# PSUM bank placement of the folded context-projection product in the first layer, and the synchronisation of its readers

A Trainium2 kernel in raw Bass, reviewed for correctness before it was run.

## The reference

~~~python
import numpy as np
import jax
import jax.numpy as jnp
def _softmax(x, axis=-1):
    return jax.nn.softmax(x, axis=axis)
def _gelu(x):
    return jax.nn.gelu(x, approximate=True)
def _silu(x):
    return jax.nn.silu(x)
def _sigmoid(x):
    return jax.nn.sigmoid(x)
def _layernorm(x, axis=-1, eps=1e-05):
    m = jnp.mean(x, axis=axis, keepdims=True)
    v = jnp.var(x, axis=axis, keepdims=True)
    return (x - m) / jnp.sqrt(v + eps)
def _scatter_add(tgt, idx, src, axis=0):
    return tgt.at[idx].add(src)
def _segment_sum(src, seg, n):
    return jax.ops.segment_sum(src, seg, n)
kernel_name = 'mk_conv_seq_d2_conv_nchw512_r2_c64233'
def setup_inputs(seed: int=0):
    np.random.seed(seed)
    _w = jnp.asarray
    def _rec_inputs():
        import jax
        import jax.numpy as jnp
        _gk = jax.random.key(seed)
        x = -9.26e-05 + 0.9999 * jax.random.normal(jax.random.fold_in(_gk, 1), (8, 256, 48, 48), jnp.float32)
        return x
    x = _rec_inputs()
    def _L0_conv_setup():
        import jax, jax.numpy as jnp
        import numpy as np
        HEADS = 8
        def _conv1x1(x, W, b):
            return jnp.einsum('nchw,oc->nohw', x, W) + b[None, :, None, None]
        key = jax.random.key(seed)
        ks = jax.random.split(key, 5)
        n, c, h, w = (8, 256, 48, 48)
        kc, vc = (256, 256)
        s = 0.02
        return {'x': jax.random.normal(ks[0], (n, c, h, w), jnp.float32), 'Wk': jax.random.normal(ks[1], (kc, c), jnp.float32) * s, 'bk': jnp.zeros((kc,), jnp.float32), 'Wq': jax.random.normal(ks[2], (kc, c), jnp.float32) * s, 'bq': jnp.zeros((kc,), jnp.float32), 'Wv': jax.random.normal(ks[3], (vc, c), jnp.float32) * s, 'bv': jnp.zeros((vc,), jnp.float32), 'Wp': jax.random.normal(ks[4], (c, vc), jnp.float32) * s, 'bp': jnp.zeros((c,), jnp.float32)}
    _L0_conv_all = _L0_conv_setup()
    _L0_conv_in = {k: v for k, v in _L0_conv_all.items() if k in ('Wk', 'bk', 'Wq', 'bq', 'Wv', 'bv', 'Wp', 'bp')}
    del _L0_conv_all
    def _L1_conv_setup():
        import jax, jax.numpy as jnp
        import numpy as np
        DIM = 8
        HEADS = 32
        INNER = HEADS * DIM
        CIN = 256
        COUT = 256
        SCALE = 5
        G = 3 * HEADS
        EPS_ATT = 1e-15
        EPS_BN = 1e-05
        def _aggreg(qkv, w_dw, w_pw):
            y = jax.lax.conv_general_dilated(qkv, w_dw, window_strides=(1, 1), padding=[(2, 2), (2, 2)], dimension_numbers=('NCHW', 'OIHW', 'NCHW'), feature_group_count=3 * INNER)
            B, C, H, W = y.shape
            yg = y.reshape(B, G, DIM, H, W)
            out = jnp.einsum('gok,bgkhw->bgohw', w_pw, yg)
            return out.reshape(B, C, H, W)
        def _relu_linear_att(qkv):
            B, C, H, W = qkv.shape
            N = H * W
            qkv = qkv.astype(jnp.float32).reshape(B, -1, 3 * DIM, N)
            q = jax.nn.relu(qkv[:, :, :DIM])
            k = jax.nn.relu(qkv[:, :, DIM:2 * DIM])
            v = qkv[:, :, 2 * DIM:]
            v1 = jnp.concatenate([v, jnp.ones_like(v[:, :, :1])], axis=2)
            vk = jnp.einsum('bhdn,bhen->bhde', v1, k)
            out = jnp.einsum('bhde,bhen->bhdn', vk, q)
            out = out[:, :, :-1] / (out[:, :, -1:] + EPS_ATT)
            return out.reshape(B, -1, H, W)
        key = jax.random.key(seed)
        ks = jax.random.split(key, 7)
        B, H, W = (2, 64, 64)
        x = jax.random.normal(ks[0], (B, CIN, H, W), dtype=jnp.float32)
        w_qkv = jax.random.normal(ks[1], (3 * INNER, CIN), dtype=jnp.float32) * 0.02
        w_dw = jax.random.normal(ks[2], (3 * INNER, 1, SCALE, SCALE), dtype=jnp.float32) * 0.05
        w_pw = jax.random.normal(ks[3], (G, DIM, DIM), dtype=jnp.float32) * 0.1
        w_proj = jax.random.normal(ks[4], (COUT, 2 * INNER), dtype=jnp.float32) * 0.02
        bn_gamma = jnp.ones((COUT,), dtype=jnp.float32)
        bn_beta = jnp.zeros((COUT,), dtype=jnp.float32)
        return {'x': x, 'w_qkv': w_qkv, 'w_dw': w_dw, 'w_pw': w_pw, 'w_proj': w_proj, 'bn_gamma': bn_gamma, 'bn_beta': bn_beta}
    _L1_conv_all = _L1_conv_setup()
    _L1_conv_in = {k: v for k, v in _L1_conv_all.items() if k in ('w_qkv', 'w_dw', 'w_pw', 'w_proj', 'bn_gamma', 'bn_beta')}
    del _L1_conv_all
    return {'x': x, 'L0_conv_Wk': _L0_conv_in['Wk'], 'L0_conv_bk': _L0_conv_in['bk'], 'L0_conv_Wq': _L0_conv_in['Wq'], 'L0_conv_bq': _L0_conv_in['bq'], 'L0_conv_Wv': _L0_conv_in['Wv'], 'L0_conv_bv': _L0_conv_in['bv'], 'L0_conv_Wp': _L0_conv_in['Wp'], 'L0_conv_bp': _L0_conv_in['bp'], 'L1_conv_w_qkv': _L1_conv_in['w_qkv'], 'L1_conv_w_dw': _L1_conv_in['w_dw'], 'L1_conv_w_pw': _L1_conv_in['w_pw'], 'L1_conv_w_proj': _L1_conv_in['w_proj'], 'L1_conv_bn_gamma': _L1_conv_in['bn_gamma'], 'L1_conv_bn_beta': _L1_conv_in['bn_beta']}
def reference(x, L0_conv_Wk, L0_conv_bk, L0_conv_Wq, L0_conv_bq, L0_conv_Wv, L0_conv_bv, L0_conv_Wp, L0_conv_bp, L1_conv_w_qkv, L1_conv_w_dw, L1_conv_w_pw, L1_conv_w_proj, L1_conv_bn_gamma, L1_conv_bn_beta):
    import jax
    import jax.numpy as jnp
    def _L0_conv_ref(x, Wk, bk, Wq, bq, Wv, bv, Wp, bp):
        import jax, jax.numpy as jnp
        import numpy as np
        HEADS = 8
        def _conv1x1(x, W, b):
            return jnp.einsum('nchw,oc->nohw', x, W) + b[None, :, None, None]
        n, c, h, w = x.shape
        kc, vc = (Wk.shape[0], Wv.shape[0])
        hk, hv = (kc // HEADS, vc // HEADS)
        hw = h * w
        keys = _conv1x1(x, Wk, bk).reshape(n, HEADS, hk, hw)
        queries = _conv1x1(x, Wq, bq).reshape(n, HEADS, hk, hw)
        values = _conv1x1(x, Wv, bv).reshape(n, HEADS, hv, hw)
        keyS = jax.nn.softmax(keys, axis=3)
        queryS = jax.nn.softmax(queries, axis=2)
        context = jnp.einsum('nhkp,nhvp->nhkv', keyS, values)
        attended = jnp.einsum('nhkv,nhkp->nhvp', context, queryS)
        aggregated = attended.reshape(n, vc, h, w)
        out = _conv1x1(aggregated, Wp, bp) + x
        return out
    def _L1_conv_ref(x, w_qkv, w_dw, w_pw, w_proj, bn_gamma, bn_beta):
        import jax, jax.numpy as jnp
        import numpy as np
        DIM = 8
        HEADS = 32
        INNER = HEADS * DIM
        CIN = 256
        COUT = 256
        SCALE = 5
        G = 3 * HEADS
        EPS_ATT = 1e-15
        EPS_BN = 1e-05
        def _aggreg(qkv, w_dw, w_pw):
            y = jax.lax.conv_general_dilated(qkv, w_dw, window_strides=(1, 1), padding=[(2, 2), (2, 2)], dimension_numbers=('NCHW', 'OIHW', 'NCHW'), feature_group_count=3 * INNER)
            B, C, H, W = y.shape
            yg = y.reshape(B, G, DIM, H, W)
            out = jnp.einsum('gok,bgkhw->bgohw', w_pw, yg)
            return out.reshape(B, C, H, W)
        def _relu_linear_att(qkv):
            B, C, H, W = qkv.shape
            N = H * W
            qkv = qkv.astype(jnp.float32).reshape(B, -1, 3 * DIM, N)
            q = jax.nn.relu(qkv[:, :, :DIM])
            k = jax.nn.relu(qkv[:, :, DIM:2 * DIM])
            v = qkv[:, :, 2 * DIM:]
            v1 = jnp.concatenate([v, jnp.ones_like(v[:, :, :1])], axis=2)
            vk = jnp.einsum('bhdn,bhen->bhde', v1, k)
            out = jnp.einsum('bhde,bhen->bhdn', vk, q)
            out = out[:, :, :-1] / (out[:, :, -1:] + EPS_ATT)
            return out.reshape(B, -1, H, W)
        residual = x
        qkv = jnp.einsum('oc,bchw->bohw', w_qkv, x)
        qkv_ms = jnp.concatenate([qkv, _aggreg(qkv, w_dw, w_pw)], axis=1)
        out = _relu_linear_att(qkv_ms).astype(qkv_ms.dtype)
        out = jnp.einsum('oc,bchw->bohw', w_proj, out)
        mean = jnp.mean(out, axis=(0, 2, 3), keepdims=True)
        var = jnp.var(out, axis=(0, 2, 3), keepdims=True)
        out = (out - mean) * jax.lax.rsqrt(var + EPS_BN)
        out = out * bn_gamma[None, :, None, None] + bn_beta[None, :, None, None]
        return out + residual
    def _gn(v, G=32, eps=1e-05):
        B_, C_, H_, W_ = v.shape
        g = v.reshape(B_, G, C_ // G, H_, W_)
        m = jnp.mean(g, axis=(2, 3, 4), keepdims=True)
        s = jnp.var(g, axis=(2, 3, 4), keepdims=True)
        return ((g - m) / jnp.sqrt(s + eps)).reshape(v.shape)
    def _ln_c(v, eps=1e-06):
        m = jnp.mean(v, axis=1, keepdims=True)
        s = jnp.var(v, axis=1, keepdims=True)
        return (v - m) / jnp.sqrt(s + eps)
    def _ln_t(v, eps=1e-05):
        m = jnp.mean(v, axis=-1, keepdims=True)
        s = jnp.var(v, axis=-1, keepdims=True)
        return (v - m) / jnp.sqrt(s + eps)
    def _to_tokens(v):
        B_, C_, H_, W_ = v.shape
        return v.reshape(B_, C_, H_ * W_).transpose(0, 2, 1)
    def _from_tokens(t, like):
        B_, C_, H_, W_ = like.shape
        return t.transpose(0, 2, 1).reshape(B_, C_, H_, W_)
    x = _L0_conv_ref(x, L0_conv_Wk, L0_conv_bk, L0_conv_Wq, L0_conv_bq, L0_conv_Wv, L0_conv_bv, L0_conv_Wp, L0_conv_bp)
    x = _L1_conv_ref(x, L1_conv_w_qkv, L1_conv_w_dw, L1_conv_w_pw, L1_conv_w_proj, L1_conv_bn_gamma, L1_conv_bn_beta)
    return x
_drawn_inputs = setup_inputs
def setup_inputs(seed=0):
    import zlib
    import numpy as np
    out = dict(_drawn_inputs(seed))
    spreads = {'L0_conv_bk': (0.0, 0.8),
     'L0_conv_bq': (0.0, 0.8),
     'L0_conv_bv': (0.0, 0.1),
     'L0_conv_bp': (0.0, 0.1),
     'L1_conv_bn_gamma': (1.0, 0.2),
     'L1_conv_bn_beta': (0.0, 0.1)}
    factors = {'L0_conv_Wk': 8.0, 'L0_conv_Wq': 8.0}
    for name, (base, spread) in spreads.items():
        noise = np.random.default_rng([zlib.crc32(name.encode()), seed]).standard_normal(out[name].shape)
        drawn = base * np.exp(spread * noise) if base else spread * noise
        out[name] = jnp.asarray(drawn.astype(out[name].dtype))
    for name, factor in factors.items():
        out[name] = (out[name] * factor).astype(out[name].dtype)
    return out
~~~

## The kernel before

This version failed with a data race:

~~~text
PsumBankConflict: PSUM bank conflict (core 0): DVE READ(kx) and the earlier Activation READ(kx) both use PSUM bank 1, partitions 0-31, and nothing orders them: the earlier instruction is Activation instruction #45 and engine DVE is only synchronized with Activation instructions through #44. Two engines may not access one 2048-byte PSUM bank within the same 32-partition quadrant at the same time, reads included and whether or not their bytes overlap (here partitions 0-127 on Activation and 0-127 on DVE): the bank is one single-ported RAM per partition and the hardware does not arbitrate. On trn2 the NEFF runs to completion and NRT reports TRAINIUM_NC_ERROR_TYPE_PSUM_COLLISION (NRT_EXEC_COMPLETED_WITH_ERR, code 1004), a colliding read can return corrupted data and a colliding Activation or DVE write is mostly dropped; measured for every pairing of a PE write, an Activation read or write and a DVE read or write in one block, clean across quadrants and across banks. Order the two with a semaphore wait, or put them on different banks. (neuron-cc's scheduler fences such pairs, in a pass concourse does not run; Tile serializes the accesses to each PSUM bank.)
Prior Instruction I-4325 : ACT Activation out=[dt.float32r@mthi_set+256:[[512, 128], [1, 256]]] in=[dt.float32@kx_set+768:[[1024, 128], [1, 256]], 0, dt.float32@rk_set+1:[[2, 128], [1, 1]], 0] func=ActivationFunctionType.Copy  update:S[l0_mthi_ready]++1
[cut]
~~~

Parts that the change does not touch are left out, as marked.

~~~python
from contextlib import ExitStack
import concourse.bass as bass
from concourse import mybir
from concourse.alu_op_type import AluOpType as ALU
ACT = mybir.ActivationFunctionType
F32 = mybir.dt.float32
F32R = mybir.dt.float32r
AX = mybir.AxisListType
P = 128
NIMG, C, H, W = 8, 256, 48, 48
HW = H * W
CT = C // P
CHUNK = 8 * W
NCH = HW // CHUNK
HEADS0, HD0 = 8, 32
PAIR = 2 * P
NPAIR = HW // PAIR
DIM, SCALE5 = 8, 5
NU = 6
PARTS = (1, 2, 1, 2, 0, 0)
HALVES = (0, 0, 1, 1, 0, 1)
EPS_ATT, EPS_BN = 1e-15, 1e-5
NG = 8
PY, PX = H // 2, W // 4
PLANE = PY * PX
ROW = PX + 1
PADDED = (PY + 1) * ROW
COLUMNS = (2, 3, 0, 1)
NB = 16
HB = NB // 2
KROWS = 3
OUTS = DIM * NG
WINDOW = PY * ROW
DT, AG = -(-NG * PADDED // P), HW // (2 * P)
DG = -(-DT // 2)
QPAD = DT * P
PRODUCTS = ((0, 0, 0), (0, 1, 0), (2, 0, 1), (2, 1, 1))
SEG = (0, None, DG, 2 * DG)
NTR = 2 * DG
SPIN = HW // 2
SPINS = [[lane // 16 * 16 + 2 * k + lane % 2 for lane in range(32)] for k in range(DIM)]
# ... lines 42 to 53 left out
    pieces, first = [], 0
    for shape in shapes:
        size = 1
        for n in shape:
            size *= n
        names = "abc"[:len(shape)]
        pieces.append(array[:, first:first + size].rearrange(
            f"p ({' '.join(names)}) -> p {' '.join(names)}", **{k: n for k, n in zip(names, shape)}))
        first += size
    return pieces
def phase_l0(nc, dram, sem):
    with ExitStack() as ctx:
        def sb(name, shape, dtype=F32):
            return ctx.enter_context(nc.sbuf_tensor(name, shape, dtype))
        def ps(name, shape):
            return ctx.enter_context(nc.psum_tensor(name, shape, F32))
        xs = sb("xs", [P, 2, CT, HW])
        xhi = sb("xhi", [P, 2, CT, HW], F32R)
        xlo = sb("xlo", [P, 2, CT, HW], F32R)
        wkqv = sb("wkqv", [P, CT, 3 * C])
        whi = sb("whi", [P, CT, 3 * C], F32R)
        wlo = sb("wlo", [P, CT, 3 * C], F32R)
        wp = sb("wp", [P, CT, C])
        bqv = sb("bqv", [P, 2, C])
        bkp = sb("bkp", [P, 2, CT])
        ident = sb("ident0", [P, P])
        mask32 = sb("mask32", [P, P])
        keys = sb("keys", [P, CT, HW])
        nmax = sb("nmax", [P, CT])
        ksum = sb("ksum", [P, CT])
        rk = sb("rk", [P, CT])
        vT = sb("vT", [P, HW // P, C])
        ekT = sb("ekT", [P, 2, 2, C])
        ctxm = sb("ctxm", [P, CT, P])
        qs = sb("qs", [P, NPAIR, 2, HEADS0, HD0])
        qmx = sb("qmx", [P, 2, 2 * HEADS0])
        qsm = sb("qsm", [P, 2, 2 * HEADS0])
        qrc = sb("qrc", [P, 2, 2 * HEADS0])
        mthi = sb("mthi", [P, CT, C], F32R)
        mtlo = sb("mtlo", [P, CT, C], F32R)
        qnhi = sb("qnhi", [P, 2, CT, PAIR], F32R)
        qnlo = sb("qnlo", [P, 2, CT, PAIR], F32R)
        kx = ps("kx", [P, 2, 512])
        qv = ps("qv", [P, 4, 512])
        ep = ps("ep", [P, 2, 512])
        def ebank(n):
            return ep[:, n % 2, :].rearrange("p (t c) -> p t c", t=2)
        (w_in, wkqv_in, w_hi, w_lo, x_in0, x_in1, x_out0, x_out1, hi_ready, lo_ready, k_filled, k_freed, nmax_ready, exp_done,
         qv_filled, v_done, q_added, e_filled, e_freed, ctx_step, ctx_masked, rk_ready, m_filled, mthi_ready, mtlo_ready, qnlo_ready, q_maxed,
         q_shifted, q_exp, q_summed, q_recip, q_ready, x_filled, x1_done) = (
            sem(f"l0_{n}") for n in (
                "w_in wkqv_in w_hi w_lo x_in0 x_in1 x_out0 x_out1 hi_ready lo_ready k_filled k_freed nmax_ready exp_done "
                "qv_filled v_done q_added e_filled e_freed ctx_step ctx_masked rk_ready m_filled mthi_ready mtlo_ready qnlo_ready q_maxed "
                "q_shifted q_exp q_summed q_recip q_ready x_filled x1_done").split())
        x_in, x_out = (x_in0, x_in1), (x_out0, x_out1)
        NW = 5
        NE = 2 * NPAIR
        NK = CT * NCH
        PIECES = 4
        PIECE = HW // PIECES
        x_first = [sem(f"l0_x_first{s}") for s in range(PIECES)]
        def piece(array, par, s):
            return array[:, par, :, s * PIECE:(s + 1) * PIECE]
        def split_input(eng, par, it):
            eng.wait_ge(x_in[1 - par], (it + 1) * 16)
            return 1 - par
        block = ctx.enter_context(nc.Block())
        @block.sync
        def _(sp):
            sp.dma_start(wkqv[:], dram["wkqv"]).then_inc(wkqv_in, 16)
            for s in range(PIECES):
                sp.dma_start(piece(xs, 0, s), dram["x"][0][:, :, s * PIECE:(s + 1) * PIECE]).then_inc(x_first[s], 16)
            for dst, name in ((wp, "wp"), (bqv, "bqv"), (bkp, "bkp"), (ident, "ident"), (mask32, "mask32")):
                sp.dma_start(dst[:], dram[name]).then_inc(w_in, 16)
            sp.dma_start(xs[:, 1], dram["x"][1]).then_inc(x_in[1], 16)
            for it in range(0, NIMG // 2 - 1):
                for par in range(2):
                    written = settle(sp, (2 * it + par + 1) * NPAIR)
                    stored = settle(sp, (it + 1) * 16)
                    here = settle(sp, 2 * it + par)
                    there = settle(sp, 2 * it + par + 2)
                    sp.wait_ge(x1_done, written)
                    sp.dma_start(image_of(dram["x1"], here),
                                 xs[:, par]).then_inc(x_out[par], 16)
                    sp.wait_ge(x_out[par], stored)
                    sp.dma_start(xs[:, par], image_of(dram["x"], there)).then_inc(x_in[par], 16)
            for par in range(2):
                n = NIMG - 2 + par
                sp.wait_ge(x1_done, (n + 1) * NPAIR)
                sp.dma_start(dram["x1"][n], xs[:, par]).then_inc(x_out[par], 16)
            for par in range(2):
                sp.wait_ge(x_out[par], 16 * NIMG // 2)
        @block.tensor
        def _(pe):
            pe.wait_ge(w_hi, 1)
            pe.wait_ge(w_lo, 1)
            def product3(out, left, right, start, stop):
                (lhi, llo), (rhi, rlo) = left, right
                nc.tensor.matmul(out, lhi, rhi, start=start, stop=False, skip_group_check=True)
                nc.tensor.matmul(out, lhi, rlo, start=False, stop=False, skip_group_check=True)
                return nc.tensor.matmul(out, llo, rhi, start=False, stop=stop, skip_group_check=True)
            def image(n, par):
                def x_part(kc, first, size):
                    return tuple(x[:, par, kc, first:first + size] for x in (xhi, xlo))
                def w_part(kc, first, size):
                    return tuple(w[:, kc, first:first + size] for w in (whi, wlo))
                def key_group(g):
                    m, c = g // NCH, g % NCH
                    if n == 0 and m == 0:
                        pieces = -(-(c + 1) * CHUNK // PIECE)
                        pe.wait_ge(hi_ready, pieces)
                        pe.wait_ge(lo_ready, pieces)
                    if g < 2:
                        wait_count(pe, x1_done, n * NPAIR - 1 + g)
                    else:
                        pe.wait_ge(k_freed, n * NK + g - 1)
                    for kc in range(CT):
                        mm = product3(kx[:, (g + 1) % 2, :CHUNK], w_part(kc, m * P, P), x_part(kc, c * CHUNK, CHUNK),
                                      kc == 0, kc == CT - 1)
                    mm.then_inc(k_filled, 1)
                def token_major(g):
                    wait_count(pe, v_done, n * NPAIR + g - 1)
                    wait_count(pe, q_added, n * NPAIR + g - 1)
                    for t in range(2):
                        for kc in range(CT):
                            mm = product3(qv[:, 2 * (g % 2) + t, :], x_part(kc, (2 * g + t) * P, P),
                                          w_part(kc, C, 2 * C), kc == 0, kc == CT - 1)
                    mm.then_inc(qv_filled, 1)
                def turn_keys(g):
                    if g == 0:
                        pe.wait_ge(exp_done, (n + 1) * CT)
                    wait_count(pe, e_freed, n * NE + g - 1)
                    if g < 2:
                        wait_count(pe, qnlo_ready, n * NPAIR)
                    for t in range(2):
                        for h in range(CT):
                            mm = nc.tensor.transpose(ebank(g)[:, t, h * P:(h + 1) * P],
                                                     keys[:, h, (2 * g + t) * P:(2 * g + t + 1) * P], ident[:])
                    mm.then_inc(e_filled, 1)
                def context(g):
                    pe.wait_ge(e_freed, n * NE + g + 1)
                    pe.wait_ge(v_done, n * NPAIR + g + 1)
                    if g == 0:
                        pe.wait_ge(k_freed, (n + 1) * NK)
                    for t in range(2):
                        for h in range(CT):
                            mm = nc.tensor.matmul(kx[:, 0, h * P:(h + 1) * P],
                                                  vT[:, 2 * g + t, h * P:(h + 1) * P],
                                                  ekT[:, g % 2, t, h * P:(h + 1) * P],
                                                  start=(g == 0 and t == 0 and h == 0),
                                                  stop=(g == NPAIR - 1 and t == 1), skip_group_check=True)
                    mm.then_inc(ctx_step, 1)
                def turn_queries(g):
                    k = NPAIR + g
                    pe.wait_ge(q_ready, n * NPAIR + g + 1)
                    pe.wait_ge(e_freed, n * NE + k - 1)
                    if g >= 2:
                        pe.wait_ge(qnlo_ready, n * NPAIR + g - 1)
                    for t in range(2):
                        for h in range(CT):
                            src = qs[:, g, t, 4 * h:4 * h + 4, :].rearrange("p a b -> p (a b)")
                            mm = nc.tensor.transpose(ebank(k)[:, h, t * P:(t + 1) * P], src, ident[:])
                    mm.then_inc(e_filled, 1)
                def x1_group(g):
                    pe.wait_ge(e_freed, n * NE + NPAIR + g + 1)
                    pe.wait_ge(qnlo_ready, n * NPAIR + g + 1)
                    if g >= 2:
                        pe.wait_ge(x1_done, n * NPAIR + g - 1)
                    for kc in range(CT):
                        if g == 0:
                            pe.wait_ge(mthi_ready, n * CT + kc + 1)
                            pe.wait_ge(mtlo_ready, n * CT + kc + 1)
                        for m in range(CT):
                            mm = product3(kx[:, g % 2, m * PAIR:(m + 1) * PAIR],
                                          tuple(a[:, kc, m * P:(m + 1) * P] for a in (mthi, mtlo)),
                                          tuple(a[:, g % 2, kc, :] for a in (qnhi, qnlo)), kc == 0, kc == CT - 1)
                    mm.then_inc(x_filled, 1)
                if n:
                    pe.wait_ge(hi_ready, (n + 1) * PIECES)
                    pe.wait_ge(lo_ready, (n + 1) * PIECES)
                for g in range(NK):
                    key_group(g)
                if n == 0:
                    pe.wait_ge(w_in, 16 * NW)
                for g in range(NPAIR):
                    token_major(g)
                    if g >= 2:
                        turn_keys(g - 2)
                    if g >= 3:
                        context(g - 3)
                for g in range(NPAIR - 2, NPAIR):
                    turn_keys(g)
                    context(g - 1)
                turn_queries(0)
                context(NPAIR - 1)
                turn_queries(1)
                pe.wait_ge(ctx_masked, n + 1)
                for h in range(CT):
                    mm = nc.tensor.matmul(kx[:, 1, h * C:(h + 1) * C], ctxm[:, h], wp[:, h],
                                          start=True, stop=True, skip_group_check=True)
                mm.then_inc(m_filled, 1)
                for g in range(NPAIR):
                    if g < NPAIR - 2:
                        turn_queries(g + 2)
                    x1_group(g)
            for par in range(2):
                image(par, par)
            for it in range(1, NIMG // 2):
                for par in range(2):
                    image(2 * it + par, par)
        @block.scalar
        def _(act):
            act.wait_ge(wkqv_in, 16)
            nc.scalar.copy(whi[:], wkqv[:]).then_inc(w_hi, 1)
            def high(par, s):
                nc.scalar.copy(piece(xhi, par, s), piece(xs, par, s)).then_inc(hi_ready, 1)
            for s in range(PIECES):
                act.wait_ge(x_first[s], 16)
                high(0, s)
            act.wait_ge(w_in, 16 * NW)
            def image(n, par, it, nxt):
                def exponentials(g):
                    act.wait_ge(e_filled, n * NE + g + 1)
                    wait_count(act, ctx_step, n * NPAIR + g - 1)
                    nc.scalar.copy(ekT[:, g % 2], ebank(g)).then_inc(e_freed, 1)
                def exp_q(g):
                    act.wait_ge(q_shifted, n * NPAIR + g + 1)
                    nc.scalar.activation(qs[:, g], qs[:, g], ACT.Exp).then_inc(q_exp, 1)
                wait_count(act, e_filled, n * NE)
                for g in range(NK):
                    m, c = g // NCH, g % NCH
                    act.wait_ge(k_filled, n * NK + g + 1)
                    nc.scalar.activation(keys[:, m, c * CHUNK:(c + 1) * CHUNK], kx[:, (g + 1) % 2, :CHUNK],
                                         ACT.Identity, bias=bkp[:, 0, m:m + 1]).then_inc(k_freed, 1)
                wait_count(act, rk_ready, n)
                for m in range(CT):
                    act.wait_ge(nmax_ready, n * CT + m + 1)
                    nc.scalar.activation(keys[:, m, :], keys[:, m, :], ACT.Exp, bias=nmax[:, m:m + 1],
                                         accum_out=ksum[:, m:m + 1]).then_inc(exp_done, 1)
                for g in range(NPAIR):
                    if g >= 2:
                        exponentials(g - 2)
                    exp_q(g)
                    if nxt and 3 <= g < 3 + PIECES:
                        if g == 3:
                            wait_count(act, qv_filled, n * NPAIR)
                        high(split_input(act, par, it), g - 3)
                for g in range(NPAIR - 2, NPAIR):
                    exponentials(g)
                def queries(g):
                    act.wait_ge(e_filled, n * NE + NPAIR + g + 1)
                    wait_count(act, x_filled, n * NPAIR + (g - 1 if g >= 2 else 0))
                    nc.scalar.copy(qnhi[:, g % 2], ebank(NPAIR + g)).then_inc(e_freed, 1)
                for g in range(2):
                    queries(g)
                act.wait_ge(m_filled, n + 1)
                act.wait_ge(rk_ready, n + 1)
                wait_count(act, mtlo_ready, n * CT)
                wait_count(act, x_filled, n * NPAIR)
                for h in range(CT):
                    nc.scalar.activation(mthi[:, h], kx[:, 1, h * C:(h + 1) * C], ACT.Copy, scale=rk[:, h:h + 1]
                                         ).then_inc(mthi_ready, 1)
                for g in range(2, NPAIR):
                    queries(g)
            for par in range(2):
                image(par, par, 0, True)
            for it in range(1, NIMG // 2 - 1):
                for par in range(2):
                    image(2 * it + par, par, it, True)
            for par in range(2):
                image(NIMG - 2 + par, par, NIMG // 2 - 1, par == 0)
        @block.gpsimd
        def _(pool):
            def low(n, par, s):
                pool.wait_ge(hi_ready, n * PIECES + s + 1)
                nc.gpsimd.tensor_tensor(piece(xlo, par, s), piece(xs, par, s), piece(xhi, par, s).bitcast(F32),
                                        ALU.subtract).then_inc(lo_ready, 1)
            def image(n, par, nxt):
                for g in range(NPAIR):
                    pool.wait_ge(q_recip, n * NPAIR + g + 1)
                    qh = qs[:, g].rearrange("p t h d -> p (t h) d")
                    nc.gpsimd.tensor_tensor(qh, qh, qrc[:, g % 2].rearrange("p (h o) -> p h o", o=1).to_broadcast(
                        [P, 2 * HEADS0, HD0]), ALU.mult).then_inc(q_ready, 1)
                if nxt:
                    for s in range(PIECES):
                        low(n + 1, 1 - par, s)
            for par in range(2):
                image(par, par, True)
            for it in range(1, NIMG // 2 - 1):
                for par in range(2):
                    image(2 * it + par, par, True)
            for par in range(2):
                image(NIMG - 2 + par, par, par == 0)
        @block.vector
        def _(dve):
            dve.wait_ge(w_hi, 1)
            nc.vector.tensor_tensor(wlo[:], wkqv[:], whi[:].bitcast(F32), ALU.subtract).then_inc(w_lo, 1)
            for s in range(PIECES):
                dve.wait_ge(hi_ready, s + 1)
                nc.vector.tensor_tensor(piece(xlo, 0, s), piece(xs, 0, s), piece(xhi, 0, s).bitcast(F32),
                                        ALU.subtract).then_inc(lo_ready, 1)
            dve.wait_ge(w_in, 16 * NW)
            def image(n, par):
                def values(g):
                    dve.wait_ge(qv_filled, n * NPAIR + g + 1)
                    if g == 0:
                        wait_count(dve, ctx_step, n * NPAIR)
                    nc.vector.tensor_tensor(vT[:, 2 * g:2 * g + 2, :], qv[:, 2 * (g % 2):2 * (g % 2) + 2, C:2 * C],
                                            bqv[:, 1:2, :].to_broadcast([P, 2, C]), ALU.add).then_inc(v_done, 1)
                def shift_q(g):
# ... lines 364 to 366 left out
                    qh = qs[:, g].rearrange("p t h d -> p (t h) d")
                    nc.vector.tensor_tensor(q, qv[:, 2 * (g % 2):2 * (g % 2) + 2, 0:C],
                                            bqv[:, 0:1, :].to_broadcast([P, 2, C]), ALU.add).then_inc(q_added, 1)
                    dve.wait_ge(q_added, n * NPAIR + g + 1)
                    nc.vector.tensor_reduce(qmx[:, g % 2], qh, AX.X, ALU.max).then_inc(q_maxed, 1)
                    dve.wait_ge(q_maxed, n * NPAIR + g + 1)
                    nc.vector.tensor_tensor(qh, qh, qmx[:, g % 2].rearrange("p (h o) -> p h o", o=1).to_broadcast(
                        [P, 2 * HEADS0, HD0]), ALU.subtract).then_inc(q_shifted, 1)
                def sum_q(g):
                    qh = qs[:, g].rearrange("p t h d -> p (t h) d")
                    dve.wait_ge(q_exp, n * NPAIR + g + 1)
                    nc.vector.tensor_reduce(qsm[:, g % 2], qh, AX.X, ALU.add).then_inc(q_summed, 1)
                    dve.wait_ge(q_summed, n * NPAIR + g + 1)
                    wait_count(dve, q_ready, n * NPAIR + g - 1)
                    nc.vector.reciprocal(qrc[:, g % 2], qsm[:, g % 2]).then_inc(q_recip, 1)
                def low_q(g):
                    dve.wait_ge(e_freed, n * NE + NPAIR + g + 1)
                    wait_count(dve, x_filled, n * NPAIR + (g - 1 if g >= 2 else 0))
                    nc.vector.tensor_tensor(qnlo[:, g % 2], ebank(NPAIR + g), qnhi[:, g % 2].bitcast(F32),
                                            ALU.subtract).then_inc(qnlo_ready, 1)
                def add_x(g):
                    dve.wait_ge(x_filled, n * NPAIR + g + 1)
                    for m in range(CT):
                        xt = xs[:, par, m, g * PAIR:(g + 1) * PAIR]
                        last = nc.vector.scalar_tensor_tensor(out=xt, in0=kx[:, g % 2, m * PAIR:(m + 1) * PAIR],
                                                              scalar=bkp[:, 1, m:m + 1], in1=xt,
                                                              op0=ALU.add, op1=ALU.add)
                    last.then_inc(x1_done, 1)
                wait_count(dve, exp_done, n * CT)
                for m in range(CT):
                    dve.wait_ge(k_freed, n * NK + (m + 1) * NCH)
                    nc.vector.tensor_reduce(nmax[:, m:m + 1], keys[:, m, :], AX.X, ALU.max,
                                            negate=True).then_inc(nmax_ready, 1)
                for g in range(NPAIR):
                    values(g)
                    shift_q(g)
                    if g >= 1:
                        sum_q(g - 1)
                sum_q(NPAIR - 1)
                dve.wait_ge(exp_done, (n + 1) * CT)
                wait_count(dve, mthi_ready, n * CT)
                wait_count(dve, mtlo_ready, n * CT)
                nc.vector.reciprocal(rk[:], ksum[:]).then_inc(rk_ready, 1)
                dve.wait_ge(ctx_step, (n + 1) * NPAIR)
                nc.vector.tensor_tensor(ctxm[:], kx[:, 0, 0:CT * P].rearrange("p (h k) -> p h k", h=CT),
                                        mask32[:].rearrange("p (o k) -> p o k", o=1).to_broadcast([P, CT, P]),
                                        ALU.mult).then_inc(ctx_masked, 1)
                low_q(0)
                low_q(1)
                dve.wait_ge(rk_ready, n + 1)
                for h in range(CT):
                    dve.wait_ge(mthi_ready, n * CT + h + 1)
                    nc.vector.scalar_tensor_tensor(out=mtlo[:, h], in0=kx[:, 1, h * C:(h + 1) * C], scalar=rk[:, h:h + 1],
                                                   in1=mthi[:, h].bitcast(F32), op0=ALU.mult, op1=ALU.subtract
                                                   ).then_inc(mtlo_ready, 1)
                for g in range(NPAIR):
                    if 1 <= g < NPAIR - 1:
                        low_q(g + 1)
                    add_x(g)
            for par in range(2):
                image(par, par)
            for it in range(1, NIMG // 2):
                for par in range(2):
                    image(2 * it + par, par)
def phase_l1(nc, dram, sem, bnst, q, x1, work, early):
    with ExitStack() as ctx:
        def sb(name, shape, dtype=F32):
            return ctx.enter_context(nc.sbuf_tensor(name, shape, dtype))
        def ps(name, shape):
            return ctx.enter_context(nc.psum_tensor(name, shape, F32))
        wqkv = sb("wqkv", [P, CT, NU, P])
        wproj = sb("wproj", [P, 4, C])
        taps = sb("taps", [P, 2, NB, DIM + KROWS * NG])
        wc = sb("wc", [P, NB, KROWS, DIM, NG])
        ident = sb("ident1", [P, P])
        mask8 = sb("mask8", [P, 2, P])
        headsel = sb("headsel", [P, 2, 2, 32])
        spread = sb("spread", [P, 2, 4, P], F32R)
        qpad, rep, kva, stage, vkraw = cut(work, (2, QPAD), (2, NB * PADDED + ROW), (2, HW), (2, HB // 2, PLANE), (2, P + 1))
        rcp = work[:, 5 * CT * HW:5 * CT * HW + 2 * CHUNK]
        kvT = sb("kvT", [P, 2, 2, 2, P + 1])
        vkm = sb("vkm", [P, 2, P])
        vkmT = sb("vkmT", [P, 2, P])
        dsel = sb("dsel", [P, 4, 2, 32])
        mt = sb("mt1", [P, 4, C])
        rhi = sb("rhi", [P, 2, CHUNK], F32R)
        rlo = sb("rlo", [P, 2, CHUNK], F32R)
        spun = sb("spun", [P, 2, SPIN])
        sums = sb("sums", [P, 2, DIM])
        vkd = sb("vkd", [P, 2, DIM + 1])
        pj = ps("pj", [P, 2, 512])
        cv = ps("cv", [P, 2, 512])
        tr = ps("tr", [P, 2, 512])
        vk = ps("vk", [P, 512])
        ao = ps("ao", [P, 512])
        (w_in, w_first, taps_in0, taps_in1, x_in, zeroed, ones_set, wc_ready, pj_filled, pj_freed, rep_in0, rep_in1,
         padded_out0, padded_out1, cv_filled, cv_freed, lay_stored0, lay_stored1, lay_stored2, lay_stored3, lay_done0, lay_done1, lay_done2, lay_done3, spun_ready, spun_summed, vkd_ready, tr_filled, tr_freed, vk_step, vk_freed,
         vkm_ready, dsel_ready, sa_filled, sa_freed, sb_filled, sb_freed, den_filled, den_freed, r_ready,
         bc_filled, bc_freed, q_copied, rhi_ready, rlo_ready, spread_ready, y_filled, y_freed, bn_done, y_out) = (
            sem(f"l1_{n}") for n in (
# ... lines 467 to 473 left out
        NFIRST, NW = 1, 5
        last_image = NIMG - 1
        NDEN = NCH // 2
        NREP, NLAY = 16, 16
        Y_CHUNKS = {1: (0, 1), 2: (2, 3), 3: (4, 5)}
        SPREADS = {(0, 5): range(0, 2), (0, 6): range(2, 5), (0, 7): range(5, 8),
# ... lines 480 to 506 left out
        def _(sp):
# ... lines 508 to 514 left out
            def replicate(i, u):
# ... lines 516 to 524 left out
                sp.dma_start(rep[:, u % 2, 0:NB * PADDED - 1], bass.AP(
                    rows.tensor, rows.offset, [[NB * PADDED, P // 2], [1, 2], [1, NB * PADDED - 1]])).then_inc(rep_in[u % 2], 16)
            def lay_store(i, u):
                for h in range(2):
# ... lines 529 to 579 left out
            for n, (y, x, loaded) in enumerate(early):
                sp.dma_start(y, dram["y"][n]).then_inc(loaded, 16)
                if x is not None:
                    sp.dma_start(x, dram["x1"][n]).then_inc(loaded, 16)
        @block.tensor
        def _(pe):
            pe.wait_ge(w_first, 16 * NFIRST)
            def project(i, u, chunks=range(NG)):
                if u == 0:
                    pe.wait_ge(x_in, 16 * i + 16)
                for c in chunks:
                    g = i * (NU * NG) + u * NG + c
                    wait_count(pe, pj_freed, g - 1)
                    for kc in range(CT):
                        mm = nc.tensor.matmul(pj[:, c % 2, :PLANE], wqkv[:, kc, u, :],
                                              x1[:, kc, c * PLANE:(c + 1) * PLANE],
                                              start=(kc == 0), stop=(kc == CT - 1))
                    mm.then_inc(pj_filled, 1)
            def convolve(i, u, j):
                if j == 0:
# ... lines 600 to 605 left out
                for dy in range(KROWS):
                    for b in range(2):
                        first = (2 * j + b) * PADDED + dy * ROW
                        window = rep[:, u % 2, first:first + WINDOW].rearrange("p (r c) -> p r c", c=ROW)[:, :, 0:PX]
                        mm = nc.tensor.matmul(cv[64 * b:64 * b + 64, j % 2, :PLANE],
                                              wc[:, 2 * j + b, dy].rearrange("p c o -> p (c o)"), window,
                                              start=(dy == 0), stop=(dy == KROWS - 1), skip_group_check=True)
                mm.then_inc(cv_filled, 1)
            def product(i, p, groups):
                u, source, _ = PRODUCTS[p]
                base = i * NTR + SEG[p]
                last = groups_of(p) - 1
                def step(g):
# ... lines 619 to 622 left out
                    for t in tiles_of(p, g):
                        mm = nc.tensor.matmul(vk[:, 0:P + 1], kvT[:, g % 2, 0, t, 0:P], kvT[:, g % 2, 1, t, :],
                                              start=(g == 0 and t == 0), stop=(g == last and t == tiles_of(p, g)[-1]))
                    mm.then_inc(vk_step, 1)
                for g in groups:
                    if g == 0 and source == 0:
# ... lines 629 to 636 left out
                    for t in tiles_of(p, g):
                        for kv in range(2):
                            first = (2 * g + t) * P
                            src = (kva if source else qpad)[:, kv, first:first + P]
                            mm = nc.tensor.transpose(tr[:, g % 2, (2 * kv + t) * P:(2 * kv + t + 1) * P], src, ident[:])
                    mm.then_inc(tr_filled, 1)
                    if g >= 1:
                        step(g - 1)
                    if g == last:
                        step(g)
            def turn_product(i, p):
                pe.wait_ge(vkm_ready, 4 * i + p + 1)
                wait_count(pe, sb_freed, 4 * i + p)
                nc.tensor.transpose(ao[:, 0:P], vkm[:, p % 2, :], ident[:]).then_inc(sa_filled, 1)
            def project_product(i, p):
                pe.wait_ge(sa_freed, 4 * i + p + 1)
                wait_count(pe, sb_freed, 4 * i + p)
                nc.tensor.matmul(ao[:, P:P + C], vkmT[:, p % 2, :], wproj[:, slot_of(p), :],
                                 start=True, stop=True, skip_group_check=True).then_inc(sb_filled, 1)
            def denominators(i, d):
# ... lines 657 to 666 left out
                for e in range(2):
                    for j in range(4):
                        c = 2 * d + e
                        mm = nc.tensor.matmul(ao[32 * j:32 * j + 32, 0:CHUNK], dsel[:, j, e, :],
                                              q[:, j, c * CHUNK:(c + 1) * CHUNK], start=(e == 0), stop=(e == 1),
                                              skip_group_check=True)
                mm.then_inc(den_filled, 1)
            def spread_out(i, ks):
                for k in ks:
# ... lines 676 to 682 left out
                    else:
                        if k == 0:
                            pe.wait_ge(tr_freed, (i + 1) * NTR + DG)
                        wait_count(pe, bc_freed, 4 * NCH * i + (k - 1 if k >= 2 else 0))
                    nc.tensor.matmul(bc_bank(i, k)[:, :CHUNK], spread[:, c % 2, j, :], rhi[:, d % 2, :],
                                     start=True, stop=False)
                    nc.tensor.matmul(bc_bank(i, k)[:, :CHUNK], spread[:, c % 2, j, :], rlo[:, d % 2, :],
                                     start=False, stop=True).then_inc(bc_filled, 1)
            def output(i, chunks, u):
# ... lines 692 to 695 left out
                for c in chunks:
                    for m in range(CT):
# ... lines 698 to 700 left out
                        for j in range(4):
                            mm = nc.tensor.matmul(y_bank(k)[:, :CHUNK], mt[:, j, m * P:(m + 1) * P],
                                                  q[:, j, c * CHUNK:(c + 1) * CHUNK], start=(j == 0), stop=(j == 3))
                        mm.then_inc(y_filled, 1)
            def image(i, prev, nxt):
                for u in range(NU):
# ... lines 707 to 762 left out
        def _(act):
# ... lines 764 to 789 left out
            def convolve(i, u, j):
                if j % 4 == 0:
                    wait_count(act, lay_stored[(u - 1) % 2][j // 4], laid_at(i, u - 1))
                act.wait_ge(cv_filled, i * (NU * NG) + u * NG + j + 1)
                nc.scalar.activation(stage[:, j // 4, j % 4], cv[:, j % 2, :PLANE], ACT.Copy if PARTS[u] == 2 else ACT.Relu
                                     ).then_inc(cv_freed, 1)
            def product(i, p, groups):
# ... lines 797 to 1026 left out
def phase_out(nc, dram, sem, bnst, q, x1, early):
    with ExitStack() as ctx:
        def sb(name, shape):
            return ctx.enter_context(nc.sbuf_tensor(name, shape, F32))
# ... lines 1031 to 1045 left out
        NB = len(buffers)
# ... lines 1047 to 1066 left out
        def _(act):
# ... lines 1068 to 1070 left out
            for k in range(NIMG):
# ... lines 1072 to 1074 left out
                for m in range(CT):
                    last = nc.scalar.activation(y[:, m], y[:, m], ACT.Identity, bias=sh[:, m:m + 1], scale=sc[:, m:m + 1])
                last.then_inc(scaled, 1)
        @block.vector
# ... lines 1079 to 1101 left out
def build(nc, dram):
    with ExitStack() as ctx:
        def sem(name):
            return ctx.enter_context(nc.semaphore(name))
        bnst = ctx.enter_context(nc.sbuf_tensor("bnst", [P, CT, NIMG, NCH, 6], F32))
        phase_l0(nc, dram, sem)
        q = ctx.enter_context(nc.sbuf_tensor("q", [P, 4, HW], F32))
        x1 = ctx.enter_context(nc.sbuf_tensor("x1", [P, CT, HW], F32))
        work = ctx.enter_context(nc.sbuf_tensor("work", [P, 5 * CT * HW + 2 * CHUNK], F32))
# ... lines 1111 to 1115 left out
def layouts(inputs):
# ... lines 1117 to 1124 left out
    out["wkqv"] = wkqv.reshape(CT, P, 3 * C).transpose(1, 0, 2)
    out["wp"] = a["L0_conv_Wp"].T.reshape(CT, P, C).transpose(1, 0, 2)
    out["bqv"] = np.broadcast_to(np.stack([a["L0_conv_bq"], a["L0_conv_bv"]]), (P, 2, C))
    out["bkp"] = np.stack([columns(a["L0_conv_bk"], CT), columns(a["L0_conv_bp"], CT)], 1)
# ... lines 1129 to 1162 left out
def kernel(**inputs):
# ... lines 1164 to 1168 left out
    for name, a in layouts(inputs).items():
        arrays[f"in_{name}"] = a
        dram[name] = nc.dram_tensor(f"in_{name}", a.shape, mybir.dt.from_np(a.dtype), kind="ExternalInput").ap()
    for name in ("x1", "y"):
        dram[name] = nc.dram_tensor(f"scratch_{name}", (NIMG, P, CT, HW), F32).ap()
    dram["padded"] = nc.dram_tensor("scratch_padded", (2, NG, P, PADDED), F32).ap()
    dram["phases"] = nc.dram_tensor("scratch_phases", (2, NG, P, PLANE), F32).ap()
    dram["out"] = nc.dram_tensor("out_0", (NIMG, P, CT, HW), F32, kind="ExternalOutput").ap()
# ... lines 1177 to 1182 left out
~~~

## The change

The folded matrix (masked context times `wp`) is made one 128-row half at a time, so that the scalar engine rounds half 1 to `mthi` while the vector engine forms the residual `mtlo` of half 0. The change gives each half its own PSUM bank through `mbank(h)`: half 0 stays in `kx[:, 1]` and half 1 goes to `qv[:, 2]`, which is idle once the token-major projections are drained. An extra wait in `token_major(1)` keeps the next image from refilling that bank before both readers have finished.

~~~diff
--- before.py
+++ after.py
@@ -97,8 +97,10 @@
         qv = ps("qv", [P, 4, 512])
         ep = ps("ep", [P, 2, 512])
         def ebank(n):
             return ep[:, n % 2, :].rearrange("p (t c) -> p t c", t=2)
+        def mbank(h):
+            return kx[:, 1, 0:C] if h == 0 else qv[:, 2, 0:C]
         (w_in, wkqv_in, w_hi, w_lo, x_in0, x_in1, x_out0, x_out1, hi_ready, lo_ready, k_filled, k_freed, nmax_ready, exp_done,
          qv_filled, v_done, q_added, e_filled, e_freed, ctx_step, ctx_masked, rk_ready, m_filled, mthi_ready, mtlo_ready, qnlo_ready, q_maxed,
          q_shifted, q_exp, q_summed, q_recip, q_ready, x_filled, x1_done) = (
             sem(f"l0_{n}") for n in (
@@ -173,8 +175,10 @@
                     mm.then_inc(k_filled, 1)
                 def token_major(g):
                     wait_count(pe, v_done, n * NPAIR + g - 1)
                     wait_count(pe, q_added, n * NPAIR + g - 1)
+                    if g == 1:
+                        wait_count(pe, mtlo_ready, n * CT)
                     for t in range(2):
                         for kc in range(CT):
                             mm = product3(qv[:, 2 * (g % 2) + t, :], x_part(kc, (2 * g + t) * P, P),
                                           w_part(kc, C, 2 * C), kc == 0, kc == CT - 1)
@@ -248,9 +252,9 @@
                 context(NPAIR - 1)
                 turn_queries(1)
                 pe.wait_ge(ctx_masked, n + 1)
                 for h in range(CT):
-                    mm = nc.tensor.matmul(kx[:, 1, h * C:(h + 1) * C], ctxm[:, h], wp[:, h],
+                    mm = nc.tensor.matmul(mbank(h), ctxm[:, h], wp[:, h],
                                           start=True, stop=True, skip_group_check=True)
                 mm.then_inc(m_filled, 1)
                 for g in range(NPAIR):
                     if g < NPAIR - 2:
@@ -310,9 +314,9 @@
                 act.wait_ge(rk_ready, n + 1)
                 wait_count(act, mtlo_ready, n * CT)
                 wait_count(act, x_filled, n * NPAIR)
                 for h in range(CT):
-                    nc.scalar.activation(mthi[:, h], kx[:, 1, h * C:(h + 1) * C], ACT.Copy, scale=rk[:, h:h + 1]
+                    nc.scalar.activation(mthi[:, h], mbank(h), ACT.Copy, scale=rk[:, h:h + 1]
                                          ).then_inc(mthi_ready, 1)
                 for g in range(2, NPAIR):
                     queries(g)
             for par in range(2):
@@ -415,9 +419,9 @@
                 low_q(1)
                 dve.wait_ge(rk_ready, n + 1)
                 for h in range(CT):
                     dve.wait_ge(mthi_ready, n * CT + h + 1)
-                    nc.vector.scalar_tensor_tensor(out=mtlo[:, h], in0=kx[:, 1, h * C:(h + 1) * C], scalar=rk[:, h:h + 1],
+                    nc.vector.scalar_tensor_tensor(out=mtlo[:, h], in0=mbank(h), scalar=rk[:, h:h + 1],
                                                    in1=mthi[:, h].bitcast(F32), op0=ALU.mult, op1=ALU.subtract
                                                    ).then_inc(mtlo_ready, 1)
                 for g in range(NPAIR):
                     if 1 <= g < NPAIR - 1:
~~~

## The check

The check is the build for the chip, then a run in the instruction-level simulator with its race detector on. The run must end, and the outputs must be finite and agree with the reference within bounds. The ways it can end:

A. it passes
B. a data race: two accesses to the same memory (SBUF, PSUM or DRAM) that nothing orders, a PSUM bank conflict among them
C. a semaphore race: a wait that different increments can meet, or an increment or clear that is not ordered with a wait and can change what the wait sees
D. deadlock or hang: instructions wait on each other for ever, whether the build finds the cycle, the simulator stops, or the run times out
E. NaN or inf turns up in an output or on the way
F. wrong values: finite, but they differ from the reference by more than the check allows
G. a read of memory that was never written or still holds another tile's data, or an access out of bounds
H. the build refuses the kernel: no space, an operand or instruction that the hardware rules do not allow, or a check of the builder such as low-precision accumulation
I. the chip stops the program with an error

## The review, before the run

**Banks.** `kx` holds banks 0-1, `qv` 2-5 and `ep` 6-7. `mbank(0)` is bank 1 and `mbank(1)` is bank 4. Both are `[P, 256]`, matching `mthi[:, h]` and the matmul output.

**The reported conflict.** DVE reads `mbank(0)` after `mthi_ready >= n*CT+1`, while ACT may be reading `mbank(1)`. These are now different banks. DVE reads `mbank(1)` only after ACT's second increment. Closed.

**Bank 4 before the write.** NPAIR is 9, so the last token-major group in `qv[:, 2:4]` is g=7. DVE waits on `q_added` itself before its reductions and increments `ctx_masked` later. PE's `pe.wait_ge(ctx_masked, n + 1)` therefore covers both readers. Closed.

**Bank 4 afterwards.** The next writer is `token_major(1)` of the next image. PE has already waited in `x1_group(0)` for `mthi_ready` and `mtlo_ready` up to `n*CT+2`, so the new wait is redundant but harmless. It asks for `n*CT`, exactly what earlier images supply, so it cannot deadlock.

**Bank 1.** Its last key group is g=10, covered by `k_freed >= (n+1)*NK` in `context(0)`. `x1_group(1)` follows the `mtlo_ready` waits of `x1_group(0)`. The next image's `key_group(0)` waits for `x1_done` 9n-1, which covers `add_x(7)`. Safe.

**ep banks.** `turn_queries(g)` waits for `qnlo_ready` g-1 and `low_q(g)` waits for ACT's `e_freed`. ACT and DVE never share a bank unordered there. Safe.

**Reused SBUF.** `mthi` waits on `x_filled` and `mtlo_ready`, `rk` on `mthi_ready` and `mtlo_ready`, and `ksum` on `rk_ready`. `mtlo` is safe because `add_x` waited for every `x_filled`. Safe.

**Accumulation, the least trusted place.** The earlier run stopped at the bank conflict, before any `x1_group` result could be compared. The loop there is `for kc in range(CT)` outside and `for m in range(CT)` inside. The output is `kx[:, g % 2, m * PAIR:(m + 1) * PAIR]` and start is `kc == 0`. PAIR is 256, so m=0 (columns 0-255) and m=1 (columns 256-511) share one 2 KiB bank and all four quadrants.

The Trainium skill's PSUM page says that a starting matmul clears the written bits of the whole bank in the quadrants it writes, without touching the data. A later non-starting matmul overwrites where the bit is clear. The sequence is:

1. kc=0, m=0 starts, and three products sum into columns 0-255.
2. kc=0, m=1 starts, which clears the bits of columns 0-255 too.
3. kc=1, m=0 does not start. Its first matmul finds clear bits and overwrites the kc=0 sum; the next two add.
4. kc=1, m=1 accumulates correctly.

Output channels 0-127 therefore lose the contribution of attention channels 0-127 (heads 0-3), in every group and image. `skip_group_check=True` silences any group check, and all values stay finite.

The code relies on bank-wide clearing elsewhere. `context` starts only at `g == 0 and t == 0 and h == 0` and expects h=1's bits to be cleared by it. If clearing were per column, h=1 would instead add onto the key scores of `key_group(11)`, which filled columns 0-383 of bank 0. Both loops cannot be right. The interleaved groups in `convolve` and `denominators` use different quadrants, so they are sound.

**Size.** The lost term is roughly 0.03 against a residual near 1. It also carries part of the per-channel mean of x1, which the second layer's linear attention averages and its batch norm rescales. It should exceed any bound that makes the hi/lo split worthwhile.

**Not visible.** Most of the second layer is left out, so a later race there cannot be excluded.

A 4%, B 5%, C 1%, D 1%, E 1%, F 86%, G 1%, H 1%, I 0%.

Forecast: F.

## The result

The version gave wrong values.

~~~text
output 0 (8, 256, 48, 48): relative error 5.442e-02 (under 2e-2 is asked for); farthest at (7, 194, 2, 0): 1.5427993535995483 for -1.3227487802505493
~~~

## The repair

A later version passed the same check. Against the failing version:

~~~diff
--- before.py
+++ after.py
@@ -224,19 +224,20 @@
                     if g >= 2:
                         pe.wait_ge(x1_done, n * NPAIR + g - 1)
                     for kc in range(CT):
                         if g == 0:
                             pe.wait_ge(mthi_ready, n * CT + kc + 1)
                             pe.wait_ge(mtlo_ready, n * CT + kc + 1)
                         for m in range(CT):
                             mm = product3(kx[:, g % 2, m * PAIR:(m + 1) * PAIR],
                                           tuple(a[:, kc, m * P:(m + 1) * P] for a in (mthi, mtlo)),
-                                          tuple(a[:, g % 2, kc, :] for a in (qnhi, qnlo)), kc == 0, kc == CT - 1)
+                                          tuple(a[:, g % 2, kc, :] for a in (qnhi, qnlo)), kc == 0 and m == 0,
+                                          kc == CT - 1)
                     mm.then_inc(x_filled, 1)
                 if n:
                     pe.wait_ge(hi_ready, (n + 1) * PIECES)
                     pe.wait_ge(lo_ready, (n + 1) * PIECES)
                 for g in range(NK):
                     key_group(g)
                 if n == 0:
                     pe.wait_ge(w_in, 16 * NW)
                 for g in range(NPAIR):
~~~

## Why

**The fault.** It lies in `x1_group`, which the change does not touch. That routine runs `for kc in range(CT)` outside `for m in range(CT)`, writes to `kx[:, g % 2, m * PAIR:(m + 1) * PAIR]`, and passes `kc == 0` as the start flag. PAIR is 256 fp32 columns. The two output halves, m=0 in columns 0-255 and m=1 in columns 256-511, therefore fill one 2 KiB bank over all 128 partitions. Both accumulations are open at the same time.

The Trainium skill's PSUM page states that a starting matmul clears the written bits of the whole bank in every quadrant it writes, and leaves the data alone. A matmul without the flag adds where the bit is set and overwrites where it is clear. `product3` gives the flag only to the first of its three matmuls, so each group `g` runs as follows:

1. kc=0, m=0: the first matmul starts, and the other two add. Columns 0-255 hold the kc=0 sum with their bits set.
2. kc=0, m=1: the first matmul starts and clears the bits of the whole bank, columns 0-255 included. Columns 256-511 then receive their kc=0 sum.
3. kc=1, m=0: the first matmul finds clear bits in columns 0-255 and overwrites the kc=0 sum. The next two add to the new value.
4. kc=1, m=1: the bits are set, so the sum is complete.

`add_x` then adds a half-finished product to `xs` for output channels 0-127. The part missing is the contribution of key channels 0-127, which are heads 0-3. This happens in all 9 groups of all 8 images. Every value stays finite, every access is ordered and `skip_group_check=True` silences the group check, so only the comparison objects.

**The message.** The farthest element is at channel 194, which belongs to the half that `x1_group` summed correctly. This is no contradiction. The second layer multiplies all 256 channels of x1 by `w_qkv` and then normalises over all images, so an error in channels 0-127 reaches every output channel. No run shows x1 itself, so the split between the halves is derived from the code.

**What the change did.** Moving the second half to `qv[:, 2]` answered the earlier bank conflict. The run ended and reached the comparison with no conflict reported. The two matmuls into `mbank` are single starting products with nothing accumulated afterwards, so clearing does not affect them. The earlier version had the same `x1_group` lines, but its run stopped at the conflict before any output was compared.

**The repair.** The start flag becomes `kc == 0 and m == 0`. One clear now opens the bank. With m=1 and kc=0 the bits of columns 256-511 are still clear, so its first matmul overwrites whatever was there, and everything after it adds. Neither half loses a term.

This is a cure and not a silencing: it restores the missing summand, and it is the only difference between the failing version and the one that passed. The `kc == CT - 1` that moves to its own line is unchanged. The waits on `mthi_ready` and `mtlo_ready` appear only as context.

**Not settled.** The exact step from the lost term to 5.442e-02 was not traced. Swapping the loops so that each half finishes before the next starts should also work by the same rule, but that is not run.

## On a chip

It would also do harm on a chip: the PSUM page reports as measured on trn2 that, with two groups open in one bank and quadrant, a second starting matmul makes the first group's next matmul overwrite its partial sum, with no error raised. Nothing in this fault would stop the kernel, and it would return wrong numbers.

## The review in hindsight

The review named the cause and the letter. The deciding step was to look past the changed lines to a loop whose results the earlier run had not compared, and to write out its four (kc, m) steps against the clearing rule: "Its first matmul finds clear bits and overwrites the kc=0 sum".

The second support was the comparison with `context`, which starts only at `g == 0 and t == 0 and h == 0` and depends on the bank-wide clear. "Both loops cannot be right" turned a rule from a page into a contradiction inside the kernel.

The weak point is the size. "The lost term is roughly 0.03" carries no arithmetic, and the review did not have the bound. The run reported 5.442e-02 against 2e-2, a margin of less than three, so the claim that it "should exceed any bound that makes the hi/lo split worthwhile" was borne out for this bound with less room than the wording suggests.

## What to carry to other kernels

Where two accumulations share a PSUM bank and quadrant, write out the matmuls in issue order and follow the written bits, because a start flag clears the written bits of the whole bank in the quadrants it writes, and not just those of its own columns. If the loop over the contraction is outside the loop over the outputs, check that no later output starts in a bank and quadrant where an earlier sum is still open, and, unless (on trn2) the region was first set to 0.0 by a VectorE memset and no matmul there starts, that every quadrant written does get a start and that outputs sharing a quadrant use disjoint columns. When an earlier run stopped at a race, treat all arithmetic behind it as never compared, and read it even if the change leaves it alone.
